# A change to a kernel

A Trainium2 kernel in raw Bass. Each change is traced through the code before it is run; then its result is given, and at the end why.

## The inputs

From the reference program:

~~~python
kernel_name = 'mk_flamingo_gated_d1_seqx_r8_8a1ce5'
~~~

The reference program's inputs, by name, type and shape:

~~~text
x: float32 [128, 64, 128]
ctx_1024: float32 [128, 64, 128]
g_xattn: float32 [1]
g_ffn: float32 [1]
L0_xattn_Wq: float32 [128, 128]
L0_xattn_Wk: float32 [128, 128]
L0_xattn_Wv: float32 [128, 128]
L0_xattn_Wp: float32 [128, 128]
L0_xattn_bp: float32 [128]
L0_ffn_gate_kernel: float32 [128, 8]
L0_ffn_w0_kernel: float32 [8, 128, 256]
L0_ffn_w1_kernel: float32 [8, 128, 256]
L0_ffn_wo_kernel: float32 [8, 256, 128]
~~~

## The kernel

This version passes the check below. Parts that the changes do not touch are left out, as marked.

~~~python
from contextlib import ExitStack
import concourse.bass as bass
from concourse import mybir
F32 = mybir.dt.float32
BF16 = mybir.dt.bfloat16
F32R = mybir.dt.float32r
U32 = mybir.dt.uint32
ALU = mybir.AluOpType
ACT = mybir.ActivationFunctionType
AX_X = mybir.AxisListType.X
P = 128
NB, S, D = 128, 64, 128
H, DH = 16, 8
NT = NB * S // P
PAIRS = H // 2
E, HID = 8, 256
ET = 2 * P
CAP = NT * P + ET
SPARE = E
ZROWS = E * CAP + SPARE * ET
ROW = D + 2
NET = 2 * NT * P // ET + E
NOWHERE = 2 * NT * P
EPS = 1e-5
SCALE = float(DH) ** -0.5
# ... lines 26 to 29 left out
class Tile:
    def __init__(self, unroll, turn, k):
        self.unroll, self.turn, self.k = unroll, turn, k
        self.val = k if turn is None else unroll * turn + k
    @property
    def lap(self):
        return self.k // self.unroll + (0 if self.turn is None else self.turn)
    def buf(self, n):
        return self.k % n
    def __add__(self, n):
        return Tile(self.unroll, self.turn, self.k + n)
class Pipeline:
    def __init__(self, tiles, behind, ahead, unroll, steady):
        self.tiles, self.unroll, self.steady = tiles, unroll, steady
        self.first, self.last = -ahead, tiles - 1 + behind
        self.turns = (tiles - ahead - steady) // unroll
    def at(self, step, off):
        turn, u = step
        if turn is None:
            return Tile(self.unroll, None, u + off) if 0 <= u + off < self.tiles else None
        return Tile(self.unroll, turn, self.steady + u + off)
    def run(self, eng, body):
        for t in range(self.first, self.steady):
            body((None, t))
        with eng.Fori(0, self.turns) as turn:
            for u in range(self.unroll):
# ... lines 56 to 62 stand in the diff
def wait_for(eng, sem, t, back=0, per=1, part=None):
    v = per * (t.val - back) + (per if part is None else part + 1)
    if isinstance(v, int) and v <= 0:
        return
    eng.wait_ge(sem, v)
def wait_slot(eng, sems, t, per, back=0):
    v = per * (t.lap + 1 - back // t.unroll)
    if isinstance(v, int) and v <= 0:
        return
    eng.wait_ge(sems[t.buf(t.unroll)], v)
def carry(eng):
    eng.nop(nofuse=True)
def flamingo_block(nc, A, out):
    with ExitStack() as ctx:
        def sb(name, shape, dt=F32):
            return ctx.enter_context(nc.sbuf_tensor(name, shape, dt))
        def ps(name, banks=1):
            return ctx.enter_context(nc.psum_tensor(name, [P, banks, 512] if banks > 1 else [P, 512], F32))
        def sem(name):
# ... lines 82 to 87 stand in the diff
        wT = sb("wT", [P, 4, D])
# ... lines 89 to 91 left out
        gcol = sb("gcol", [P, 2])
# ... lines 93 to 107 stand in the diff
        kvr = sb("kvr", [P, 2, 2 * D])
# ... lines 109 to 115 left out
        on = sb("on", [P, 2, D])
        oT = sb("oT", [P, 2, D])
        zp = sb("zp", [P, 4, 2, ROW])
# ... lines 119 to 137 stand in the diff
        psH = [ps("psH0", 2), ps("psH1", 2)]
        psX = ps("psX")
        psK = ps("psK")
        psO = ps("psO")
        psG = ps("psG")
        weights_in, experts_in, tiles_in = sem("weights_in"), sem("experts_in"), sem("tiles_in")
# ... lines 144 to 164 stand in the diff
        ntf = sb("ntf", [P, E])
# ... lines 166 to 184 left out
        count_ps, table_step, filled, e_const = sem("count_ps"), sem("table_step"), sem("filled"), sem("e_const")
# ... lines 186 to 189 left out
        lists, results = A["lists"], A["results"]
        x_d = A["x"].rearrange("b s d -> (b s) d").rearrange("(t p) d -> p t d", p=P)
        c_d = A["ctx_1024"].rearrange("b s d -> (b s) d").rearrange("(t p) d -> p t d", p=P)
        o_d = out.rearrange("b s d -> (b s) d").rearrange("(t p) d -> p t d", p=P)
        def one(ap, t):
            return ap[:, t.val, :] if isinstance(t.val, int) else ap[:, bass.ds(t.val, 1), :].squeeze(1)
# ... lines 196 to 207 left out
        with nc.Block() as block:
            @block.sync
            def _(sp):
                def load(t):
# ... lines 212 to 231 stand in the diff
                    sp.dma_start(wo[:, e, :, :], A["L0_ffn_wo_kernel"][e].rearrange("(k h) d -> h k d", k=2)).then_inc(experts_in, 16)
                sp.wait_ge(e_const, 5)
# ... lines 234 to 256 left out
                def combine_step(s):
                    if t := COMBINE.at(s, 0):
                        wait_for(sp, total_done, t, back=4)
                        carry(sp)
                        sp.dma_start(yy[:, t.buf(4), :, :, :].rearrange("p i j d -> p i (j d)"),
                                     r_d[:, bass.ds(t.val, 1), :, :].squeeze(1)).then_inc(y_in[t.buf(4)], 16)
                COMBINE.run(sp, combine_step)
            @block.tensor
# ... lines 265 to 270 stand in the diff
                pe.wait_ge(wT_sb, 2)
# ... lines 272 to 277 stand in the diff
                            if h == 0:
# ... lines 279 to 281 left out
                            for b in range(2):
                                for g in (2 * h, 2 * h + 1):
                                    r, c = slice(32 * g, 32 * g + 32), slice(b * S, (b + 1) * S)
                                    last = pe.matmul(psH[h][c, g % 2, 0:256], qT[r, t.buf(2), c], kmask[r, t.buf(2), :, c],
                                                     start=True, stop=False, skip_group_check=True)
                            last.then_inc(s_ps, 1)
                    def shift(h):
                        if t := ATTENTION.at(s, 1):
                            wait_for(pe, mx_done, t, per=2, part=h)
                            for g in (2 * h, 2 * h + 1):
                                last = pe.matmul(psH[h][:, g % 2, 0:256], minus[:, :],
# ... lines 293 to 295 left out
                    def turn(h):
                        if t := ATTENTION.at(s, 1):
                            wait_for(pe, exp_done, t, per=2, part=h)
                            for n in range(4):
                                o = 256 + n % 2 * P
                                last = pe.transpose(psH[h][:, n // 2, o:o + P], ex[:, t.buf(2), h, n * P:(n + 1) * P], ident[:, :])
                            last.then_inc(p_ps, 1)
# ... lines 303 to 309 stand in the diff
                            for b in range(2):
                                o = n % 4 * P + b * S
# ... lines 312 to 364 stand in the diff
                def experts_step(s):
                    if t := EXPERTS.at(s, 2):
                        wait_slot(pe, z_in, t, 16)
                        wait_for(pe, ez_sb, t, back=2)
                        for h in range(2):
                            last = pe.transpose(psZ[t.buf(2)][:, h * P:(h + 1) * P], zin[:, t.buf(8), h, 0:D], ident[:, :])
# ... lines 371 to 392 left out
            def _(act):
# ... lines 394 to 405 left out
                act.wait_ge(zero_ready, 3)
                def attention_step(s):
                    def exponentials(h):
# ... lines 409 to 426 stand in the diff
                        for b in range(2):
                            for c in range(2):
                                src = kvr[b * S:(b + 1) * S, t.buf(2), D:2 * D] \
# ... lines 430 to 436 stand in the diff
                        wait_for(act, xc_ps, t)
                        wait_for(act, kv_ps, t, back=2)
                        nc.scalar.copy(xcT[:, t.buf(2), :], psX[:, 0:2 * P]).then_inc(xc_sb, 1)
# ... lines 440 to 444 left out
                    if t := ATTENTION.at(s, -1):
                        wait_for(act, z_ps, t)
                        wait_for(act, lg_ps, t, back=2)
                        nc.scalar.copy(zTs[:, t.buf(2), :], psG[:, P:2 * P]).then_inc(z_sb, 1)
                    if t := ATTENTION.at(s, 3):
                        wait_for(act, q_ps, t)
# ... lines 451 to 459 stand in the diff
                    pad_list(act, e)
                def experts_step(s):
# ... lines 462 to 465 left out
                    if t := EXPERTS.at(s, 0):
                        wait_for(act, y_ps, t)
                        wait_slot(act, y_out, t, 32, back=8)
                        for h in range(2):
                            last = nc.scalar.activation(ys[:, t.buf(8), h, :], psY[t.buf(2)][:, h * D:(h + 1) * D], ACT.Copy,
                                                        scale=zin[:, t.buf(8), h, D + 1:D + 2])
                        last.then_inc(y_sb, 1)
                EXPERTS.run(act, experts_step)
                def combine_step(s):
                    if t := COMBINE.at(s, 0):
                        wait_for(act, total_done, t)
                        act.dma_start(o_c[:, bass.ds(t.val, 1), :, :].squeeze(1), xr_c[:, bass.ds(t.val, 1), :, :].squeeze(1)).then_inc(out_done, 16)
                COMBINE.run(act, combine_step)
                act.wait_ge(out_done, 16 * (NT // CHUNK))
# ... lines 480 to 497 stand in the diff
                            wait_for(dve, s_ps, t, per=2, part=h)
                            wait_for(dve, shift_ps, t, back=1, per=2, part=h)
# ... lines 500 to 507 stand in the diff
                        kv = psK[:, 0:2 * D].rearrange("p (a f) -> p a f", a=2)
                        cs = cosT[:, :].unsqueeze(1).broadcast_to([P, 2, D])
                        nc.vector.tensor_tensor(ropA[:, t.buf(2), :].rearrange("p (a f) -> p a f", a=2), kv, cs, ALU.mult)
                        swapped = psK[:, 0:2 * D].rearrange("p (a f o) -> p a f o", a=2, o=2)[:, :, :, ::-1]
                        sn = sinT[:, :].rearrange("p (f o) -> p f o", o=2).unsqueeze(1).broadcast_to([P, 2, D // 2, 2])
                        nc.vector.tensor_tensor(ropB[:, t.buf(2), :].rearrange("p (a f o) -> p a f o", a=2, o=2),
# ... lines 514 to 528 stand in the diff
                        o = psO[:, 0:PAIRS * VW].rearrange("p (h w) -> p h w", w=DH + 1)
                        nc.vector.reciprocal(rden[:, :], o[:, :, DH]).then_inc(rden_done, 1)
                        wait_for(dve, rden_done, t)
                        nc.vector.tensor_tensor(on[:, t.buf(2), :].rearrange("p (h w) -> p h w", w=DH), o[:, :, 0:DH],
                                                rden[:, :].unsqueeze(2).broadcast_to([P, H, DH]), ALU.mult).then_inc(on_done, 1)
                    if t := ATTENTION.at(s, 2):
                        wait_for(dve, kT_ps, t)
# ... lines 536 to 608 stand in the diff
                dve.wait_ge(table_step, 1)
                nc.vector.tensor_tensor(padrow[:, :], cnt[:, :], base[:, :], ALU.add).then_inc(table_step, 1)
# ... lines 611 to 630 left out
                dve.wait_ge(table_step, 11)
# ... lines 632 to 637 stand in the diff
                        wait_for(dve, b_ps, t, back=2)
                        nc.vector.tensor_copy(wcur[:, t.buf(2), :, :], w01[:, bass.ds(e, 1), :, :].squeeze(1)).then_inc(w_done, 1)
# ... lines 640 to 658 left out
            def _(pool):
                nc.gpsimd.memset(ident[:, :], 0.0).then_inc(ident_ready, 1)
                pool.wait_ge(ident_ready, 1)
# ... lines 662 to 668 stand in the diff
                pool.wait_ge(bias_ready, 1)
                nc.gpsimd.iota(iot[:, :], pattern=[[1, E]], base=0, channel_multiplier=0,
                               allow_small_or_imprecise_dtypes=True).then_inc(route_ready, 1)
# ... lines 672 to 684 left out
                nc.gpsimd.iota(pad[:, :, D:D + 1].bitcast(U32), pattern=[[0, 2], [0, 1]], base=NOWHERE, channel_multiplier=0).then_inc(e_const, 1)
                def attention_step(s):
# ... lines 687 to 739 stand in the diff
                        wait_for(pool, y_sb, t)
                        carry(pool)
# ... lines 742 to 758 left out
def kernel(**inputs):
# ... lines 760 to 765 left out
    for name, a in [(n, inputs[n]) for n in _INS] + list(shape_constants().items()):
        a = _np.ascontiguousarray(a)
        arrays[f"in_{name}_dram"] = a
        args[name] = nc.dram_tensor(f"in_{name}_dram", a.shape, _mybir.dt.from_np(a.dtype), kind="ExternalInput").ap()
    args["lists"] = nc.dram_tensor("lists", (ZROWS, ROW), F32, kind="Internal").ap()
    args["results"] = nc.dram_tensor("results", (2 * NT * P, D), F32, kind="Internal").ap()
# ... lines 772 to 775 left out
~~~

## The check

Each version is built for the chip and then run in the instruction-level simulator with its race detector on. The run must end, and the outputs must be finite and agree with the reference within bounds. A version can fail by a data race, a semaphore race, a deadlock, NaN or inf, wrong values, a read of memory that it has not written, or a refusal by the build. The simulator fills memory that was never written with NaN and refuses most reads of bytes that still belong to an earlier tile. The race detector takes semaphore waits and drains, with what follows from them, as order. Queue order serves between TensorE's matmuls and transposes, except in the row-tile case below; on another engine it does not order a compute instruction's write after an earlier compute instruction's read, whatever the distance. It also counts as data races, when nothing orders them, two engines on one PSUM bank and 32-partition quadrant, reads included; two matmuls from different row tiles of one tiling mode into one bank and quadrant; and two Pool instructions in which different Q7 cores both read or both write the same 16 partitions, the cores being counted from each operand's start partition. A wait on an engine's compute instruction covers its earlier compute instructions. Most reads of SBUF or PSUM bytes last written under another tensor's name are refused, padding included.

## Change 1, to the kernel above

~~~diff
--- before.py
+++ after.py
@@ -56,7 +56,7 @@
                 body((turn, u))
         for t in range(self.steady + self.unroll * self.turns, self.last + 1):
             body((None, t))
-ATTENTION = Pipeline(NT, behind=4, ahead=4, unroll=4, steady=9)
+ATTENTION = Pipeline(NT, behind=5, ahead=3, unroll=4, steady=9)
 EXPERTS = Pipeline(NET, behind=1, ahead=2, unroll=8, steady=10)
 CHUNK = 4
 COMBINE = Pipeline(NT // CHUNK, behind=0, ahead=0, unroll=4, steady=4)
@@ -82,6 +82,9 @@
             return ctx.enter_context(nc.semaphore(name))
         xres = sb("xres", [P, NT, D])
         cring = sb("cring", [P, 4, D])
+        xring = sb("xring", [P, 4, D])
+        xb = sb("xb", [P, 4, D])
+        x1r = sb("x1r", [P, 4, D])
         ident = sb("ident", [P, P])
         minus = sb("minus", [P, P], F32R)
         wnat = sb("wnat", [P, 4, D])
@@ -93,15 +96,18 @@
         tg = sb("tg", [P, 2])
         bp = sb("bp", [P, D])
         bpg = sb("bpg", [P, D])
-        mhalf = sb("mhalf", [P, 2])
-        gatew = sb("gatew", [P, D])
+        mhalf = sb("mhalf", [P, 4])
+        gatew = sb("gatew", [P, E])
+        gatec = sb("gatec", [P, E])
+        mean_of = sb("mean_of", [P, P])
+        wst, wmv = sb("wst", [P, 6]), sb("wmv", [P, 2])
         w01 = sb("w01", [P, E, 2, HID])
         wo = sb("wo", [P, E, 2, D])
         st1, st2 = sb("st1", [P, 2, 6]), sb("st2", [P, 2, 6])
-        mv1, mv2 = sb("mv1", [P, 4, 2]), sb("mv2", [P, 2, 2])
-        ve1, ve2 = sb("ve1", [P, 4]), sb("ve2", [P, 2, 1])
-        rs1, rs2 = sb("rs1", [P, 4]), sb("rs2", [P, 2, 1])
-        xn = sb("xn", [P, 2, D])
+        mv = sb("mv", [P, 2, 4, 2])
+        ve = sb("ve", [P, 2, 4])
+        rs = sb("rs", [P, 2, 4])
+        nmr = sb("nmr", [P, 2, 2])
         xcT = sb("xcT", [P, 2, 2 * D])
         ropA = sb("ropA", [P, 2, 2 * D])
         ropB = sb("ropB", [P, 2, 2 * D])
@@ -119,19 +125,19 @@
         zTs = sb("zTs", [P, 2, D])
         top = sb("top", [P, 4, 8])
         idx = sb("idx", [P, 4, 8], U32)
-        idf = sb("idf", [P, 2, 2, 2])
-        gap = sb("gap", [P, 2, 2])
-        egap = sb("egap", [P, 2, 2])
-        den2 = sb("den2", [P, 2])
-        rden2 = sb("rden2", [P, 2])
+        idf = sb("idf", [P, 4, 2])
+        gap = sb("gap", [P, 4])
+        gaps = sb("gaps", [P, 4])
+        egap = sb("egap", [P, 4])
+        den2 = sb("den2", [P, 4])
         iot = sb("iot", [P, E])
         base = sb("base", [P, E])
-        oh = sb("oh", [P, 2, 2, 2, E])
-        chosen = sb("chosen", [P, 2, 2, E], BF16)
-        before = sb("before", [P, 2, 2, E], BF16)
-        place = sb("place", [P, 2, E])
-        hit = sb("hit", [P, 2, 2, E])
-        dest = sb("dest", [P, 2, 2, 2], U32)
+        oh = sb("oh", [P, 4, 2, E])
+        chosen = sb("chosen", [P, 4, E], BF16)
+        before = sb("before", [P, 4, E], BF16)
+        place = sb("place", [P, 4, E])
+        hit = sb("hit", [P, 4, 2, E])
+        dest = sb("dest", [P, 4, 2], U32)
         tokid = sb("tokid", [P, NT, 2], U32)
         lower = sb("lower", [P, P], BF16)
         allone = sb("allone", [P, P], BF16)
@@ -144,21 +150,22 @@
         ident_ready, zero_ready, ones_ready = sem("ident_ready"), sem("zero_ready"), sem("ones_ready")
         minus_ready = sem("minus_ready")
         wT_ps, wT_sb, tanh_ready, bias_ready = sem("wT_ps"), sem("wT_sb"), sem("tanh_ready"), sem("bias_ready")
-        st1_done, mv1_done, ve1_done, rs1_done = sem("st1_done"), sem("mv1_done"), sem("ve1_done"), sem("rs1_done")
-        xn_done, xb_done, xc_ps, xc_sb = sem("xn_done"), sem("xb_done"), sem("xc_ps"), sem("xc_sb")
+        st1_done, mv1_done, ve_done, rs_done, nm_done = sem("st1_done"), sem("mv1_done"), sem("ve_done"), sem("rs_done"), sem("nm_done")
+        xb_done, xc_ps, xc_sb = sem("xb_done"), sem("xc_ps"), sem("xc_sb")
         q_ps, kv_ps, q_sb, rope_done = sem("q_ps"), sem("kv_ps"), sem("q_sb"), sem("rope_done")
         v9_done, kT_ps, k_sb = sem("v9_done"), sem("kT_ps"), sem("k_sb")
         s_ps, mx_done, shift_ps, exp_done = sem("s_ps"), sem("mx_done"), sem("shift_ps"), sem("exp_done")
         p_ps, p_sb, pv_ps, rden_done, on_done = sem("p_ps"), sem("p_sb"), sem("pv_ps"), sem("rden_done"), sem("on_done")
         oT_ps, oT_sb, attn_ps, x1_done = sem("oT_ps"), sem("oT_sb"), sem("attn_ps"), sem("x1_done")
-        st2_done, mv2_done, ve2_done, rs2_done = sem("st2_done"), sem("mv2_done"), sem("ve2_done"), sem("rs2_done")
+        st2_done, mv2_done, wq_step, gate_ps, gate_ready, wo_ready = sem("st2_done"), sem("mv2_done"), sem("wq_step"), sem("gate_ps"), sem("gate_ready"), sem("wo_ready")
         zn_done, z_ps, z_sb, lg_ps, lg_sb = sem("zn_done"), sem("z_ps"), sem("z_sb"), sem("lg_ps"), sem("lg_sb")
-        kvr_done, z2_done, top_done, idf_done = sem("kvr_done"), sem("z2_done"), sem("top_done"), sem("idf_done")
-        oh_done, gap_done, egap_done, chosen_done = sem("oh_done"), sem("gap_done"), sem("egap_done"), sem("chosen_done")
-        before_done, place_ps, den2_done, rden2_done = sem("before_done"), sem("place_ps"), sem("den2_done"), sem("rden2_done")
+        kvr_done, top_done, idf_done = sem("kvr_done"), sem("top_done"), sem("idf_done")
+        oh_done, gap_done, gaps_done, egap_done, chosen_done = sem("oh_done"), sem("gap_done"), sem("gaps_done"), sem("egap_done"), sem("chosen_done")
+        before_done, place_ps, den2_done = sem("before_done"), sem("place_ps"), sem("den2_done")
         weight_done, place_done, hit_done, dest_done = sem("weight_done"), sem("place_done"), sem("hit_done"), sem("dest_done")
         tok_done, route_ready, pad_ready, spare_out = sem("tok_done"), sem("route_ready"), sem("pad_ready"), sem("spare_out")
         row_out = [sem(f"row_out{i}") for i in range(4)]
+        x1_out = [sem(f"x1_out{i}") for i in range(4)]
         pad = sb("pad", [P, 2, ROW])
         cnt = sb("cnt", [P, E])
         ntu = sb("ntu", [P, 2, E], U32)
@@ -212,20 +219,27 @@
                     wait_for(sp, tiles_in, t, back=1, per=32)
                     carry(sp)
                     wait_for(sp, xc_ps, t, back=4)
+                    wait_for(sp, xb_done, t, back=4)
                     carry(sp)
-                    sp.dma_start(one(xres, t), one(x_d, t)).then_inc(tiles_in, 16)
+                    sp.dma_start(xring[:, t.buf(4), :], one(x_d, t)).then_inc(tiles_in, 16)
                     sp.dma_start(cring[:, t.buf(4), :], one(c_d, t)).then_inc(tiles_in, 16)
+                def keep(t):
+                    wait_for(sp, x1_done, t)
+                    carry(sp)
+                    sp.dma_start(one(xres, t), x1r[:, t.buf(4), :]).then_inc(x1_out[t.buf(4)], 16)
                 load(Tile(4, None, 0))
                 for n, w in enumerate(("L0_xattn_Wq", "L0_xattn_Wk", "L0_xattn_Wv", "L0_xattn_Wp")):
                     sp.dma_start(wnat[:, n, :], A[w]).then_inc(weights_in, 16)
                 load(Tile(4, None, 1))
-                sp.wait_ge(zero_ready, 3)
-                sp.dma_start(gatew[:, 0:E], A["L0_ffn_gate_kernel"]).then_inc(weights_in, 16)
-                for t in range(2, 4):
+                sp.dma_start(gatew[:, :], A["L0_ffn_gate_kernel"]).then_inc(weights_in, 16)
+                for t in range(2, 8):
                     load(Tile(4, None, t))
-                with sp.Fori(1, NT // 4) as turn:
+                with sp.Fori(2, NT // 4) as turn:
                     for u in range(4):
                         load(Tile(4, turn, u))
+                        keep(Tile(4, turn, u - 8))
+                for t in range(NT - 8, NT):
+                    keep(Tile(4, None, t))
                 sp.dma_start(w01[:, :, 0, :], A["L0_ffn_w0_kernel"].rearrange("e d h -> d e h")).then_inc(experts_in, 16)
                 sp.dma_start(w01[:, :, 1, :], A["L0_ffn_w1_kernel"].rearrange("e d h -> d e h")).then_inc(experts_in, 16)
                 for e in range(E):
@@ -265,6 +279,7 @@
             def _(pe):
                 pe.wait_ge(weights_in, 16 * 11)
                 pe.wait_ge(ident_ready, 2)
+                pe.wait_ge(wq_step, 3)
                 for n in range(4):
                     last = pe.transpose(psH[0][:, 0, n * D:(n + 1) * D], wnat[:, n, :], ident[:, :])
                 last.then_inc(wT_ps, 1)
@@ -272,6 +287,8 @@
                 pe.wait_ge(ones_ready, 1)
                 pe.wait_ge(minus_ready, 1)
                 pe.wait_ge(route_ready, 5)
+                pe.matmul(psG[:, 0:E], mean_of[:, :], gatew[:, :], start=True, stop=True).then_inc(gate_ps, 1)
+                pe.wait_ge(gate_ready, 1)
                 def attention_step(s):
                     def scores(h):
                         if t := ATTENTION.at(s, 1):
@@ -303,7 +320,7 @@
                     scores(0)
                     scores(1)
                     if t := ATTENTION.at(s, 0):
-                        wait_for(pe, v9_done, t, per=4)
+                        wait_for(pe, v9_done, t)
                         wait_for(pe, x1_done, t, back=1)
                         wait_for(pe, p_sb, t, per=2, part=1)
                         for n in range(PAIRS):
@@ -312,53 +329,51 @@
                                 last = pe.matmul(psO[b * S:(b + 1) * S, n * VW:n * VW + VPAD], pT[:, t.buf(2), n // 4, o:o + S],
                                                  v9[:, t.buf(4), b, n * VW:n * VW + VPAD], start=True, stop=True)
                         last.then_inc(pv_ps, 1)
-                    if (t := ATTENTION.at(s, -2)) and t.buf(2):
-                        q = t.buf(4) // 2
+                    if (t := ATTENTION.at(s, -2)) and t.buf(4) == 3:
                         wait_for(pe, chosen_done, t)
-                        wait_for(pe, before_done, t)
+                        wait_for(pe, before_done, t, back=1)
                         wait_for(pe, lg_sb, t)
-                        pe.matmul(psG[:, 384:384 + 2 * E], lower[:, :], chosen[:, q, :, :], start=True, stop=False)
-                        pe.matmul(psG[:, 384:384 + 2 * E], allone[:, :], before[:, q, :, :], start=False, stop=True).then_inc(place_ps, 2)
+                        pe.matmul(psG[:, 384:384 + 4 * E], lower[:, :], chosen[:, :, :], start=True, stop=False)
+                        pe.matmul(psG[:, 384:384 + 4 * E], allone[:, :], before[:, :, :], start=False, stop=True).then_inc(place_ps, 4)
                     shift(0)
                     if t := ATTENTION.at(s, 2):
                         wait_for(pe, kvr_done, t)
                         pe.transpose(psK[:, 256:384], kvr[:, t.buf(2), 0:D], ident[:, :]).then_inc(kT_ps, 1)
                     shift(1)
                     if t := ATTENTION.at(s, 3):
-                        wait_for(pe, xn_done, t)
                         wait_for(pe, tiles_in, t, per=32)
                         wait_for(pe, q_sb, t, back=1)
-                        pe.transpose(psX[:, 0:P], xn[:, t.buf(2), :], ident[:, :])
+                        pe.transpose(psX[:, 0:P], xring[:, t.buf(4), :], ident[:, :])
                         pe.transpose(psX[:, P:2 * P], cring[:, t.buf(4), :], ident[:, :]).then_inc(xc_ps, 1)
                     if t := ATTENTION.at(s, 0):
                         wait_for(pe, on_done, t)
                         pe.transpose(psO[:, 256:384], on[:, t.buf(2), :], ident[:, :]).then_inc(oT_ps, 1)
                     turn(0)
-                    if t := ATTENTION.at(s, 3):
-                        wait_for(pe, xc_sb, t)
-                        pe.matmul(psX[:, 2 * P:3 * P], wT[:, 0, :], xcT[:, t.buf(2), 0:P], start=True, stop=True).then_inc(q_ps, 1)
                     if t := ATTENTION.at(s, -1):
-                        wait_for(pe, zn_done, t)
+                        wait_for(pe, x1_done, t)
                         wait_for(pe, lg_sb, t, back=1)
-                        if (n := ATTENTION.at(s, -2)) and n.buf(2):
+                        if (n := ATTENTION.at(s, -2)) and n.buf(4) == 3:
                             wait_for(pe, place_done, n)
-                        pe.transpose(psG[:, P:2 * P], zp[:, t.buf(4), 0, 0:D], ident[:, :]).then_inc(z_ps, 1)
+                        pe.transpose(psG[:, P:2 * P], x1r[:, t.buf(4), :], ident[:, :]).then_inc(z_ps, 1)
                     if t := ATTENTION.at(s, 0):
                         wait_for(pe, oT_sb, t)
                         pe.matmul(psO[:, 384:512], oT[:, t.buf(2), :], wT[:, 3, :], start=True, stop=True).then_inc(attn_ps, 1)
                     turn(1)
+                    if t := ATTENTION.at(s, -1):
+                        wait_for(pe, z_sb, t)
+                        pe.matmul(psG[:, 256:256 + E], zTs[:, t.buf(2), :], gatec[:, :], start=True, stop=True).then_inc(lg_ps, 1)
                     if t := ATTENTION.at(s, 3):
+                        wait_for(pe, xc_sb, t)
+                        pe.matmul(psX[:, 2 * P:3 * P], wT[:, 0, :], xcT[:, t.buf(2), 0:P], start=True, stop=True).then_inc(q_ps, 1)
                         wait_for(pe, k_sb, t, back=1)
                         pe.matmul(psK[:, 0:2 * D], xcT[:, t.buf(2), P:2 * P], wT[:, 1:3, :], start=True, stop=True).then_inc(kv_ps, 1)
-                    if t := ATTENTION.at(s, -1):
-                        wait_for(pe, z_sb, t)
-                        pe.matmul(psG[:, 256:384], zTs[:, t.buf(2), :], gatew[:, :], start=True, stop=True).then_inc(lg_ps, 1)
                 ATTENTION.run(pe, attention_step)
                 pe.wait_ge(before_done, NT)
                 for n in (place_done, lg_sb, x1_done):
                     pe.wait_ge(n, NT)
-                pe.matmul(psG[:, 0:E], allone[:, :], before[:, 0, 0, :], start=True, stop=True).then_inc(count_ps, 1)
+                pe.matmul(psG[:, 0:E], allone[:, :], before[:, 0, :], start=True, stop=True).then_inc(count_ps, 1)
                 pe.wait_ge(experts_in, 16 * (2 + E))
+                pe.wait_ge(wo_ready, 1)
                 pe.wait_ge(table_step, 12)
                 for n, per in ((exp_done, 2), (p_sb, 2), (q_sb, 1), (k_sb, 1), (oT_sb, 1)):
                     pe.wait_ge(n, per * NT)
@@ -409,18 +424,26 @@
                         if t := ATTENTION.at(s, 1):
                             wait_for(act, shift_ps, t, per=2, part=h)
                             wait_for(act, p_ps, t, back=2, per=2)
+                            wait_for(act, rs_done, t + (0 if t.buf(2) else 1))
                             nc.scalar.activation(ex[:, t.buf(2), h, :].rearrange("p (g c) -> p g c", g=2), psH[h][:, :, 0:256],
-                                                 ACT.Exp, scale=SCALE).then_inc(exp_done, 1)
+                                                 ACT.Exp, scale=rs[:, t.buf(4) // 2, t.buf(2):t.buf(2) + 1]).then_inc(exp_done, 1)
                     def probabilities(h):
                         if t := ATTENTION.at(s, 1):
                             wait_for(act, p_ps, t, per=2, part=h)
                             wait_for(act, pv_ps, t, back=2)
                             nc.scalar.copy(pT[:, t.buf(2), h, :].rearrange("p (g c) -> p g c", g=2),
                                            psH[h][:, :, 256:512]).then_inc(p_sb, 1)
-                    if (t := ATTENTION.at(s, -2)) and t.buf(2):
-                        wait_for(act, gap_done, t)
+                    if (t := ATTENTION.at(s, -2)) and t.buf(4) == 3:
+                        wait_for(act, gaps_done, t)
                         wait_for(act, weight_done, t, back=4)
-                        nc.scalar.activation(egap[:, t.buf(4) // 2, :], gap[:, t.buf(4) // 2, :], ACT.Exp).then_inc(egap_done, 2)
+                        nc.scalar.activation(egap[:, :], gaps[:, :], ACT.Exp).then_inc(egap_done, 4)
+                    if t := ATTENTION.at(s, -4):
+                        o = t + (0 if t.buf(2) else 1)
+                        wait_for(act, nm_done, o)
+                        wait_slot(act, row_out, t, 32, back=4)
+                        nc.scalar.activation(zp[:, t.buf(4), :, 0:D], x1r[:, t.buf(4), :].unsqueeze(1).broadcast_to([P, 2, D]), ACT.Identity,
+                                             scale=rs[:, t.buf(4) // 2, 2 + t.buf(2):3 + t.buf(2)],
+                                             bias=nmr[:, t.buf(4) // 2, t.buf(2):t.buf(2) + 1]).then_inc(zn_done, 1)
                     if t := ATTENTION.at(s, 1):
                         wait_for(act, kvr_done, t)
                         wait_for(act, pv_ps, t, back=4)
@@ -430,7 +453,8 @@
                                     .rearrange("p (n c w) -> p n c w", c=2, w=DH)[:, :, c, :]
                                 dst = v9[c * S:(c + 1) * S, t.buf(4), b, 0:PAIRS * VW] \
                                     .rearrange("p (n c w) -> p n c w", c=2, w=DH + 1)[:, :, c, 0:DH]
-                                nc.scalar.copy(dst, src).then_inc(v9_done, 1)
+                                last = nc.scalar.copy(dst, src)
+                        last.then_inc(v9_done, 1)
                     exponentials(0)
                     exponentials(1)
                     if t := ATTENTION.at(s, 3):
@@ -451,9 +475,10 @@
                         wait_for(act, s_ps, t, back=2, per=2)
                         nc.scalar.copy(qT[:, t.buf(2), :], psX[:, 2 * P:3 * P]).then_inc(q_sb, 1)
                     probabilities(1)
-                    if t := ATTENTION.at(s, -1):
-                        nc.scalar.copy(zp[:, t.buf(4), 1, 0:D], zp[:, t.buf(4), 0, 0:D]).then_inc(z2_done, 1)
                 ATTENTION.run(act, attention_step)
+                act.wait_ge(experts_in, 16 * (2 + E))
+                every = wo[:, :, :, :].rearrange("p e k d -> p (e k d)")
+                nc.scalar.activation(every, every, ACT.Copy, scale=tg[:, 1:2]).then_inc(wo_ready, 1)
                 nc.scalar.activation(warm[:, :], tg[:, 0:1], ACT.Silu).then_inc(warm_done, 1)
                 act.wait_ge(table_step, 2)
                 for e in range(1, E, 2):
@@ -480,18 +505,25 @@
             @block.vector
             def _(dve):
                 nc.vector.memset(v9[:, :, :, :], 0.0).then_inc(zero_ready, 1)
-                nc.vector.memset(gatew[:, :], 0.0).then_inc(zero_ready, 1)
+                nc.vector.memset(mean_of[:, :], 1.0 / D).then_inc(zero_ready, 1)
                 nc.vector.memset(mhalf[:, :], -0.5).then_inc(zero_ready, 1)
                 dve.wait_ge(zero_ready, 3)
                 ones = v9[:, :, :, 0:PAIRS * VW].rearrange("p u b (n w) -> p (u b) n w", w=VW)
                 nc.vector.memset(ones[0:S, :, :, DH], 1.0)
                 nc.vector.memset(ones[S:P, :, :, VW - 1], 1.0).then_inc(ones_ready, 1)
                 dve.wait_ge(weights_in, 16 * 11)
+                nc.vector.bn_stats(wst[:, :], wnat[:, 0, :]).then_inc(wq_step, 1)
+                dve.wait_ge(wq_step, 1)
+                nc.vector.bn_aggr(wmv[:, :], wst[:, :]).then_inc(wq_step, 1)
+                dve.wait_ge(wq_step, 2)
+                nc.vector.tensor_scalar(wnat[:, 0, :], wnat[:, 0, :], wmv[:, 0:1], SCALE, ALU.subtract, ALU.mult).then_inc(wq_step, 1)
                 dve.wait_ge(tanh_ready, 1)
                 nc.vector.tensor_scalar(bpg[:, :], bp[:, :], tg[:, 0:1], None, ALU.mult).then_inc(bias_ready, 1)
                 dve.wait_ge(ident_ready, 2)
                 nc.vector.tensor_scalar(minus[:, :], ident[:, :], -1.0, None, ALU.mult).then_inc(minus_ready, 1)
                 dve.wait_ge(route_ready, 5)
+                dve.wait_ge(gate_ps, 1)
+                nc.vector.tensor_tensor(gatec[:, :], gatew[:, :], psG[:, 0:E], ALU.subtract).then_inc(gate_ready, 1)
                 def attention_step(s):
                     def maxima(h):
                         if t := ATTENTION.at(s, 1):
@@ -500,8 +532,7 @@
                             nc.vector.tensor_reduce(mx[:, 8 * h:8 * h + 8].rearrange("p (g n) -> p g n", g=2),
                                                     psH[h][:, :, 0:256].rearrange("p g (n k) -> p g n k", k=S),
                                                     AX_X, ALU.max).then_inc(mx_done, 1)
-                    pair = t if (t := ATTENTION.at(s, -2)) and t.buf(2) else None
-                    choice = t if (t := ATTENTION.at(s, -1)) and t.buf(2) else None
+                    batch = t if (t := ATTENTION.at(s, -2)) and t.buf(4) == 3 else None
                     if t := ATTENTION.at(s, 2):
                         wait_for(dve, kv_ps, t)
                         wait_for(dve, kvr_done, t, back=2)
@@ -514,15 +545,10 @@
                                                 swapped, sn, ALU.mult).then_inc(rope_done, 1)
                     maxima(0)
                     maxima(1)
-                    if t := ATTENTION.at(s, 3):
-                        wait_for(dve, rs1_done, t)
-                        wait_for(dve, xc_ps, t, back=2)
-                        nc.vector.tensor_scalar(xn[:, t.buf(2), :], one(xres, t), mv1[:, t.buf(4), 0:1],
-                                                rs1[:, t.buf(4):t.buf(4) + 1], ALU.subtract, ALU.mult).then_inc(xn_done, 1)
-                    if t := pair:
+                    if t := batch:
                         wait_for(dve, place_ps, t)
-                        nc.vector.tensor_tensor(place[:, :, :], psG[:, 384:384 + 2 * E].rearrange("p (u e) -> p u e", u=2),
-                                                base[:, :].unsqueeze(1).broadcast_to([P, 2, E]), ALU.add).then_inc(place_done, 2)
+                        nc.vector.tensor_tensor(place[:, :, :], psG[:, 384:384 + 4 * E].rearrange("p (u e) -> p u e", u=4),
+                                                base[:, :].unsqueeze(1).broadcast_to([P, 4, E]), ALU.add).then_inc(place_done, 4)
                     if t := ATTENTION.at(s, 0):
                         wait_for(dve, pv_ps, t)
                         wait_for(dve, oT_ps, t, back=2)
@@ -536,73 +562,61 @@
                         wait_for(dve, s_ps, t, back=2, per=2)
                         nc.vector.tensor_tensor(kmask[:, t.buf(2), :, :], psK[:, 256:384].unsqueeze(1).broadcast_to([P, 4, D]),
                                                 hmask[:, :].unsqueeze(2).broadcast_to([P, 4, D]), ALU.mult).then_inc(k_sb, 1)
-                    if t := ATTENTION.at(s, -1):
-                        wait_for(dve, rs2_done, t)
-                        wait_slot(dve, row_out, t, 32, back=4)
-                        nc.vector.tensor_scalar(zp[:, t.buf(4), 0, 0:D], one(xres, t), mv2[:, t.buf(2), 0:1],
-                                                rs2[:, t.buf(2), :], ALU.subtract, ALU.mult).then_inc(zn_done, 1)
-                    if t := pair:
-                        q, r = t.buf(4) // 2, slice(t.buf(4) - 1, t.buf(4) + 1)
+                    if t := batch:
                         wait_for(dve, egap_done, t)
-                        nc.vector.tensor_scalar(den2[:, :], egap[:, q, :], 1.0, None, ALU.add).then_inc(den2_done, 2)
+                        nc.vector.tensor_scalar(den2[:, :], egap[:, :], 1.0, None, ALU.add).then_inc(den2_done, 4)
                         wait_for(dve, place_done, t)
-                        nc.vector.tensor_tensor(hit[:, :, :, :], oh[:, q, :, :, :],
-                                                place[:, :, :].unsqueeze(2).broadcast_to([P, 2, 2, E]), ALU.mult).then_inc(hit_done, 2)
+                        nc.vector.tensor_tensor(hit[:, :, :, :], oh[:, :, :, :],
+                                                place[:, :, :].unsqueeze(2).broadcast_to([P, 4, 2, E]), ALU.mult).then_inc(hit_done, 4)
                         wait_for(dve, den2_done, t)
-                        nc.vector.reciprocal(rden2[:, :], den2[:, :]).then_inc(rden2_done, 2)
-                    if t := pair:
+                        for i in (3, 2, 1, 0):
+                            wait_slot(dve, row_out, t + -i, 32, back=4)
+                        nc.vector.reciprocal(zp[:, :, 0, D + 1], den2[:, :]).then_inc(weight_done, 2)
                         wait_for(dve, hit_done, t)
-                        for i in (1, 0):
-                            wait_slot(dve, row_out, t + -i, 32, back=4)
                         with nc.allow_low_precision(reason="a row's number: whole and below 2**24"):
-                            nc.vector.tensor_reduce(dest[:, q, :, :], hit[:, :, :, :], AX_X, ALU.add).then_inc(dest_done, 2)
-                        wait_for(dve, rden2_done, t)
-                        nc.vector.tensor_scalar(zp[:, r, 0, D + 1], rden2[:, :], tg[:, 1:2], None, ALU.mult).then_inc(weight_done, 1)
-                        nc.vector.scalar_tensor_tensor(out=zp[:, r, 1, D + 1], in0=rden2[:, :], scalar=tg[:, 1:2],
-                                                       in1=egap[:, q, :], op0=ALU.mult, op1=ALU.mult).then_inc(weight_done, 1)
-                    if (u := ATTENTION.at(s, 4)) and not u.buf(2):
+                            nc.vector.tensor_reduce(dest[:, :, :], hit[:, :, :, :], AX_X, ALU.add).then_inc(dest_done, 4)
+                        wait_for(dve, weight_done, t, back=2)
+                        nc.vector.tensor_tensor(zp[:, :, 1, D + 1], zp[:, :, 0, D + 1], egap[:, :], ALU.mult).then_inc(weight_done, 2)
+                    if (u := ATTENTION.at(s, 3)) and not u.buf(2):
                         wait_for(dve, tiles_in, u + 1, per=32)
                         wait_for(dve, mv1_done, u, back=1)
                         for t in (u, u + 1):
-                            carry(dve)
-                            nc.vector.bn_stats(st1[:, t.buf(2), :], one(xres, t)).then_inc(st1_done, 1)
+                            nc.vector.bn_stats(st1[:, t.buf(2), :], xring[:, t.buf(4), :]).then_inc(st1_done, 1)
                     if t := ATTENTION.at(s, 0):
                         wait_for(dve, attn_ps, t)
                         wait_for(dve, xb_done, t)
-                        nc.vector.tensor_tensor(one(xres, t), psO[:, 384:512], one(xres, t), ALU.add).then_inc(x1_done, 1)
-                    if (u := ATTENTION.at(s, 4)) and not u.buf(2):
+                        wait_for(dve, zn_done, t, back=4)
+                        wait_slot(dve, x1_out, t, 16, back=4)
+                        nc.vector.tensor_tensor(x1r[:, t.buf(4), :], psO[:, 384:512], xb[:, t.buf(4), :], ALU.add).then_inc(x1_done, 1)
+                    if (u := ATTENTION.at(s, 3)) and not u.buf(2):
                         for t in (u, u + 1):
                             wait_for(dve, st1_done, t)
-                            carry(dve)
-                            nc.vector.bn_aggr(mv1[:, t.buf(4), :], st1[:, t.buf(2), :]).then_inc(mv1_done, 1)
+                            wait_for(dve, nm_done, t + (0 if t.buf(2) else 1), back=8)
+                            nc.vector.bn_aggr(mv[:, t.buf(4) // 2, t.buf(2), :], st1[:, t.buf(2), :]).then_inc(mv1_done, 1)
                     if t := ATTENTION.at(s, 0):
                         wait_for(dve, x1_done, t)
-                        carry(dve)
-                        nc.vector.bn_stats(st2[:, t.buf(2), :], one(xres, t)).then_inc(st2_done, 1)
+                        nc.vector.bn_stats(st2[:, t.buf(2), :], x1r[:, t.buf(4), :]).then_inc(st2_done, 1)
                     if t := ATTENTION.at(s, -1):
                         wait_for(dve, lg_ps, t)
-                        carry(dve)
                         nc.vector.max(top[:, t.buf(4), :], psG[:, 256:256 + E]).then_inc(top_done, 1)
                     if t := ATTENTION.at(s, 0):
                         wait_for(dve, st2_done, t)
-                        carry(dve)
-                        nc.vector.bn_aggr(mv2[:, t.buf(2), :], st2[:, t.buf(2), :]).then_inc(mv2_done, 1)
+                        wait_for(dve, nm_done, t + (0 if t.buf(2) else 1), back=4)
+                        nc.vector.bn_aggr(mv[:, t.buf(4) // 2, 2 + t.buf(2), :], st2[:, t.buf(2), :]).then_inc(mv2_done, 1)
                     if t := ATTENTION.at(s, -1):
                         wait_for(dve, top_done, t)
-                        carry(dve)
                         nc.vector.max_index(idx[:, t.buf(4), :], top[:, t.buf(4), :], psG[:, 256:256 + E]).then_inc(lg_sb, 1)
-                    if t := choice:
-                        q, r = t.buf(4) // 2, slice(t.buf(4) - 1, t.buf(4) + 1)
-                        wait_for(dve, egap_done, t, back=4)
-                        nc.vector.tensor_tensor(gap[:, q, :], top[:, r, 1], top[:, r, 0], ALU.subtract).then_inc(gap_done, 2)
+                    if (t := ATTENTION.at(s, -1)) and t.buf(4) == 3:
+                        wait_for(dve, gaps_done, t, back=4)
+                        nc.vector.tensor_tensor(gap[:, :], top[:, :, 1], top[:, :, 0], ALU.subtract).then_inc(gap_done, 4)
                         wait_for(dve, lg_sb, t)
-                        nc.vector.tensor_copy(idf[:, q, :, :], idx[:, r, 0:2]).then_inc(idf_done, 2)
+                        nc.vector.tensor_copy(idf[:, :, :], idx[:, :, 0:2]).then_inc(idf_done, 4)
                         wait_for(dve, idf_done, t)
-                        nc.vector.tensor_tensor(oh[:, q, :, :, :], iot[:, :].unsqueeze(1).unsqueeze(1).broadcast_to([P, 2, 2, E]),
-                                                idf[:, q, :, :].unsqueeze(3).broadcast_to([P, 2, 2, E]), ALU.is_equal).then_inc(oh_done, 2)
+                        nc.vector.tensor_tensor(oh[:, :, :, :], iot[:, :].unsqueeze(1).unsqueeze(1).broadcast_to([P, 4, 2, E]),
+                                                idf[:, :, :].unsqueeze(3).broadcast_to([P, 4, 2, E]), ALU.is_equal).then_inc(oh_done, 4)
                         wait_for(dve, oh_done, t)
-                        wait_for(dve, place_ps, t, back=4)
-                        nc.vector.tensor_tensor(chosen[:, q, :, :], oh[:, q, :, 0, :], oh[:, q, :, 1, :], ALU.add).then_inc(chosen_done, 2)
+                        wait_for(dve, before_done, t, back=4)
+                        nc.vector.tensor_tensor(chosen[:, :, :], oh[:, :, 0, :], oh[:, :, 1, :], ALU.add).then_inc(chosen_done, 4)
                 ATTENTION.run(dve, attention_step)
                 dve.wait_ge(count_ps, 1)
                 nc.vector.tensor_copy(cnt[:, :], psG[:, 0:E]).then_inc(table_step, 1)
@@ -632,6 +646,8 @@
                 nc.vector.tensor_tensor(table[:, 1, :], tfl[:, 1, :], first_row[:, :], ALU.add).then_inc(table_step, 1)
                 dve.wait_ge(table_step, 12)
                 dve.wait_ge(experts_in, 16 * (2 + E))
+                for n in x1_out:
+                    dve.wait_ge(n, 16 * (NT // 4))
                 def experts_step(s):
                     if t := EXPERTS.at(s, 2):
                         e = expert(dve, t)
@@ -662,7 +678,7 @@
                 nc.gpsimd.affine_select(out=ident[:, :], in_=ident[:, :], compare_op=ALU.not_equal, fill=1.0, base=0,
                                         pattern=[[-1, P]], channel_multiplier=1).then_inc(ident_ready, 1)
                 nc.gpsimd.memset(allone[:, :], 1.0).then_inc(route_ready, 1)
-                nc.gpsimd.memset(before[:, :, :, :], 0.0).then_inc(route_ready, 1)
+                nc.gpsimd.memset(before[:, :, :], 0.0).then_inc(route_ready, 1)
                 pool.wait_ge(route_ready, 2)
                 pool.wait_ge(zero_ready, 3)
                 pool.wait_ge(ones_ready, 1)
@@ -687,53 +703,60 @@
                     if t := ATTENTION.at(s, 2):
                         wait_for(pool, rope_done, t)
                         wait_for(pool, kT_ps, t, back=2)
-                        wait_for(pool, v9_done, t, back=2, per=4)
+                        wait_for(pool, v9_done, t, back=2)
                         nc.gpsimd.tensor_tensor(kvr[:, t.buf(2), :], ropA[:, t.buf(2), :], ropB[:, t.buf(2), :],
                                                 ALU.add).then_inc(kvr_done, 1)
-                    if t := ATTENTION.at(s, -4):
-                        pair = t + (0 if t.buf(2) else 1)
-                        wait_for(pool, dest_done, pair)
-                        wait_for(pool, weight_done, pair)
-                        wait_for(pool, tok_done, pair)
-                        wait_for(pool, z2_done, t)
+                    if (t := ATTENTION.at(s, -2)) and t.buf(4) == 3:
+                        src = tokid[:, t.val - 3:t.val + 1, :] if isinstance(t.val, int) else tokid[:, bass.ds(t.val - 3, 4), :]
+                        for i in (3, 2, 1, 0):
+                            wait_slot(pool, row_out, t + -i, 32, back=4)
+                        carry(pool)
+                        nc.gpsimd.tensor_copy(zp[:, :, :, D].bitcast(U32), src).then_inc(tok_done, 4)
+                        wait_for(pool, place_ps, t)
+                        wait_for(pool, before_done, t, back=1)
+                        nc.gpsimd.tensor_tensor(before[:, 0, :], before[:, 3, :], chosen[:, 3, :], ALU.add).then_inc(before_done, 1)
+                    if t := ATTENTION.at(s, 3):
+                        wait_for(pool, tiles_in, t, per=32)
+                        wait_for(pool, x1_done, t, back=4)
+                        nc.gpsimd.tensor_tensor(xb[:, t.buf(4), :], xring[:, t.buf(4), :], bpg[:, :], ALU.add).then_inc(xb_done, 1)
+                    if t := ATTENTION.at(s, -5):
+                        end = t + (3 - t.buf(4))
+                        wait_for(pool, dest_done, end)
+                        wait_for(pool, weight_done, end)
+                        wait_for(pool, tok_done, end)
+                        wait_for(pool, zn_done, t)
                         carry(pool)
                         for j in range(2):
                             nc.gpsimd.indirect_dma_start(
-                                lists, bass.IndirectOffsetOnAxis(ap=dest[:, t.buf(4) // 2, t.buf(2), j:j + 1], axis=0),
+                                lists, bass.IndirectOffsetOnAxis(ap=dest[:, t.buf(4), j:j + 1], axis=0),
                                 zp[:, t.buf(4), j, :], None).then_inc(row_out[t.buf(4)], 16)
-                    if t := ATTENTION.at(s, 3):
-                        wait_for(pool, xn_done, t)
-                        nc.gpsimd.tensor_tensor(one(xres, t), one(xres, t), bpg[:, :], ALU.add).then_inc(xb_done, 1)
-                    if (t := ATTENTION.at(s, -2)) and t.buf(2):
-                        r = slice(t.buf(4) - 1, t.buf(4) + 1)
-                        src = tokid[:, t.val - 1:t.val + 1, :] if isinstance(t.val, int) else tokid[:, bass.ds(t.val - 1, 2), :]
-                        for i in (1, 0):
-                            wait_slot(pool, row_out, t + -i, 32, back=4)
-                        carry(pool)
-                        nc.gpsimd.tensor_copy(zp[:, r, :, D].bitcast(U32), src).then_inc(tok_done, 2)
-                    if (t := ATTENTION.at(s, 4)) and not t.buf(2):
-                        r = slice(t.buf(4), t.buf(4) + 2)
-                        wait_for(pool, mv1_done, t + 1)
-                        wait_for(pool, xn_done, t, back=3)
-                        carry(pool)
-                        nc.gpsimd.tensor_scalar(ve1[:, r], mv1[:, r, 1], EPS, None, ALU.add).then_inc(ve1_done, 2)
-                        wait_for(pool, ve1_done, t + 1)
-                        nc.gpsimd.tensor_tensor(rs1[:, r], ve1[:, r], mhalf[:, :], ALU.pow).then_inc(rs1_done, 2)
-                    if t := ATTENTION.at(s, 0):
-                        wait_for(pool, mv2_done, t)
-                        carry(pool)
-                        nc.gpsimd.tensor_scalar(ve2[:, t.buf(2), :], mv2[:, t.buf(2), 1:2], EPS, None, ALU.add).then_inc(ve2_done, 1)
-                        wait_for(pool, ve2_done, t)
-                        wait_for(pool, zn_done, t, back=2)
-                        nc.gpsimd.tensor_tensor(rs2[:, t.buf(2), :], ve2[:, t.buf(2), :], mhalf[:, 0:1], ALU.pow).then_inc(rs2_done, 1)
-                    if (t := ATTENTION.at(s, -1)) and t.buf(2):
-                        q = t.buf(4) // 2
+                    t, u = ATTENTION.at(s, 0), ATTENTION.at(s, 3)
+                    if (t and t.buf(2)) or (u and not u.buf(2)):
+                        b = t.buf(4) // 2 if t else u.buf(4) // 2
+                        r = slice(0 if u else 2, 4 if t else 2)
+                        if u:
+                            wait_for(pool, mv1_done, u + 1)
+                            wait_for(pool, exp_done, u + 1, back=4, per=2)
+                        if t:
+                            wait_for(pool, mv2_done, t)
+                            wait_for(pool, zn_done, t, back=4)
+                        nc.gpsimd.tensor_scalar(ve[:, b, r], mv[:, b, r, 1], EPS, None, ALU.add).then_inc(ve_done, 2)
+                        wait_for(pool, ve_done, u + 1 if u else t, back=0 if u else -4)
+                        nc.gpsimd.tensor_tensor(rs[:, b, r], ve[:, b, r], mhalf[:, r], ALU.pow).then_inc(rs_done, 2)
+                        if t:
+                            wait_for(pool, rs_done, t, back=-4)
+                            nc.gpsimd.scalar_tensor_tensor(out=nmr[:, b, :], in0=mv[:, b, 2:4, 0], scalar=-1.0,
+                                                           in1=rs[:, b, 2:4], op0=ALU.mult, op1=ALU.mult).then_inc(nm_done, 2)
+                    if (t := ATTENTION.at(s, -1)) and t.buf(4) == 3:
+                        wait_for(pool, gap_done, t)
+                        wait_for(pool, egap_done, t, back=4)
+                        wait_for(pool, rs_done, t, back=-4)
+                        nc.gpsimd.tensor_tensor(gaps[:, :].rearrange("p (b i) -> p b i", b=2), gap[:, :].rearrange("p (b i) -> p b i", b=2),
+                                                rs[:, :, 2:4], ALU.mult).then_inc(gaps_done, 4)
                         wait_for(pool, chosen_done, t)
-                        wait_for(pool, before_done, t, back=2)
-                        nc.gpsimd.tensor_tensor(before[:, q, 1, :], before[:, q, 0, :], chosen[:, q, 0, :], ALU.add).then_inc(before_done, 1)
-                        wait_for(pool, before_done, t, back=1)
-                        wait_for(pool, place_ps, t, back=2)
-                        nc.gpsimd.tensor_tensor(before[:, 1 - q, 0, :], before[:, q, 1, :], chosen[:, q, 1, :], ALU.add).then_inc(before_done, 1)
+                        for i in range(3):
+                            wait_for(pool, before_done, t, back=4 - i)
+                            nc.gpsimd.tensor_tensor(before[:, i + 1, :], before[:, i, :], chosen[:, i, :], ALU.add).then_inc(before_done, 1)
                 ATTENTION.run(pool, attention_step)
                 def experts_step(s):
                     if t := EXPERTS.at(s, -1):
~~~

### Trace

1. Hunks in order.
- ATTENTION becomes behind=5, ahead=3.
- New buffers: rings xring, xb, x1r (4 slots each), gatec, mean_of, wst/wmv; merged mv/ve/rs, nmr; routing buffers widened from pairs to batches of 4.
- Semaphores: xn/z2/rden2/rs2 families go; ve_done, rs_done, nm_done, wq_step, gate_ps, gate_ready, wo_ready, gaps_done, x1_out[4] arrive.
- SP: `load` fills xring and waits on xb_done; `keep` stores x1r to xres.
- PE: gate mean in psG; v9_done counts 1 per tile; place for 4 tiles; transposes read xring and x1r.
- ACT: Exp scale from rs, egap batch, zn on ACT, wo scaled in place.
- DVE: Wq centred, gatec, batch routing, bn_stats from xring, x1 into x1r.
- DVE experts prelude: waits on x1_out. Pool: before, tok, xb, rows, rs/nmr, gaps.

2. Pipeline. NT=64, so first=-3, last=68, turns=(64-3-9)//4=13. The steady steps are 9..60; offset 3 reaches tile 63 and offset -5 starts at tile 4. The tail runs 61..68, where -5 gives 63. Bounds hold.

3. Weights. DVE does bn_stats, bn_aggr and tensor_scalar on `wnat[:, 0, :]` with wq_step waits of 1 and 2 between them, and PE waits for 3. The subtraction is over the input axis of Wq, since wT is the transpose, so W(x-mean) results. SCALE sits in the weight and rs comes as the Exp scale, one value per query partition. The values agree.

4. Gate. `mean_of` is covered for PE by ones_ready, which follows zero_ready 3. PE writes psG[:, 0:E], DVE reads it after gate_ps 1, and PE waits gate_ready 1 before touching psG again. Could the prelude form a cycle? wq_step comes before DVE's tanh_ready wait, and minus_ready before its gate_ps wait, so no printed cycle exists. The wT copies are left out.

5. rs counts. Pool acts on odd s. s=-3 (u=0, b=0) gives ve_done=rs_done=2; s=-1 gives 4; s=1 (t=1, u=4, b=0) gives 6; generally s+5. The wait `u + 1` gives s+5. At s=61, u is None and back=-4 gives 66=s+5. nm_done after s is s+1, which matches ACT's o+1. Exp of tile 0 waits rs_done 2. Overwriting rs[:,0,0:2] at s=1 waits exp_done 2*(5-4)+2=4, tile 1's two halves. Closed.

6. mv reuse. For u=8, nm_done back=8 asks 9-8+1=2, set in Pool step 1, which also read u=4's entries. For u=4 the wait is skipped. The order then comes from DVE's pv_ps(0) at step 0, through exp(0) and rs_done 2, to Pool's step -3 read. Ordered.

7. gaps at s=4 waits rs_done 3+4+1=8, Pool's step 3 value. Does the rs write at s=5 race with that earlier Pool read? The ve_done wait between them covers the gaps instruction, so it does not.

8. Batch routing. Tile 3: before_done reaches 3 at step 4; PE at step 5 waits for 3 and chosen_done 4. Pool then waits place_ps 4 and adds the fourth increment. DVE's batch at step 5 needs egap from ACT's step 5 start, which needs gaps from Pool step 4. Rows of tile 0 leave at step 5; the zp slot is reused by ACT at step 8 after row_out. No cycle.

9. x1r. DVE's write of tile t waits zn_done(t-4) and the x1_out slot. PE's transpose read of t-4 is before lg_ps(t-4), on which DVE has waited. The bn_stats into st2 is covered by st2_done. Keep(t-4) follows load(t+4), which needs xc_ps(t) and xb_done(t), both from step t-3. It advances. In the SP loop, turn=2,u=0 gives keep val 0, slot (-8)%4=0; slots total 16*16=256, as DVE waits.

10. xring. Readers of tile v are PE's transpose (xc_ps), Pool's xb (xb_done) and DVE's `nc.vector.bn_stats(st1[:, t.buf(2), :], xring[:, t.buf(4), :])` (st1_done). The writer for v+4 is `load`, whose whole body is printed: tiles_in(t-1), xc_ps(t-4), xb_done(t-4). Is st1 implied by any of these?
Load(4) waits tiles_in 128, xc_ps 1, xb_done 1. xc_ps 1 is PE step -3 and needs only tiles_in(0) and the prelude. xb_done 1 is Pool step -3 and needs tiles_in(0); Pool's `wait_for(pool, mv1_done, u + 1)` stands after that xb in the same step. tiles_in carries only the DMA loads. DVE reads slot 0 in its step -3, after its own prelude and tiles_in(1), and nothing in SP waits on that read.

11. Odd v checked. Load(5) waits xb_done 2, Pool step -2, which comes after mv1_done 2 in step -3, so both reads are covered. It comes after load(4) has already been issued, so it does not help slot 0.

12. Middle trip, even v=20, load(24), slot 0. xb(20) is in Pool step 17, after rope_done(19) and x1_done(16). The rope is at the head of DVE step 17; bn_stats(20) is later in that step. PE's xc_ps(20) in step 17 follows shift(1), which waits mx_done(18), again before bn_stats(20). The preceding keep(15) waits x1_done(15), which is earlier still. The read is uncovered in steady state too, at each even tile. Tile 60 is the last even tile and has no successor.

13. Remaining. wo: ACT waits experts_in, scales in place, and PE waits wo_ready; further readers of wo may be in left-out lines. The GPSIMD operands are SBUF only. DVE's gatec takes one PSUM input.

14. Forecast: waits complete, shapes and values agree, and no cycle was found. The fault met first is the SP DMA into xring slot 0 for tile 4 against DVE's bn_stats of tile 0. The wait that used to pass through xn_done and rs1 is gone and nothing replaces it. The missing order holds on every schedule, so a data race is the expected report.

Verdict before the run: it fails with a data race (chance of passing: 6 in 100).

### Result

The version was refused by the build.

~~~text
ValueError: I-5373: Engine Pool is invalid for TensorScalarPtr instruction. Must be DVE. A scalar_tensor_tensor runs only on the Vector engine (DVE), and the compiler refuses the program. Use nc.vector.scalar_tensor_tensor
  line 674, in flamingo_block: @block.gpsimd
  line 760, in _: ATTENTION.run(pool, attention_step)
  line 53, in run: body((None, t))
  line 748, in attention_step: nc.gpsimd.scalar_tensor_tensor(out=nmr[:, b, :], in0=mv[:, b, 2:4, 0], scalar=-1.0,
~~~

## Trying a fix

The message refuses `nc.gpsimd.scalar_tensor_tensor(out=nmr[:, b, :]...` at line 748: on engine Pool this instruction is invalid, and only DVE has it. The change added it to form -mean*rs after Pool's pow. Step 13 of the trace checked only memory spaces there. A repair can give the same product with operations that Pool already uses, without moving nm_done: a `tensor_scalar` by -1.0 before the pow, then a `tensor_tensor` by rs. The rs_done wait covers the earlier negation. No other Pool `scalar_tensor_tensor` is printed. Steps 10 and 12 found a second fault, hidden by the refusal: `load` overwrites xring with no wait on the even tile's bn_stats. `load` therefore needs st1_done of tile t-4.

~~~diff
--- before.py
+++ after.py
@@ -221,4 +221,5 @@
                     wait_for(sp, xc_ps, t, back=4)
                     wait_for(sp, xb_done, t, back=4)
+                    wait_for(sp, st1_done, t, back=4)
                     carry(sp)
                     sp.dma_start(xring[:, t.buf(4), :], one(x_d, t)).then_inc(tiles_in, 16)
@@ -741,4 +742,5 @@
                             wait_for(pool, mv2_done, t)
                             wait_for(pool, zn_done, t, back=4)
+                            nc.gpsimd.tensor_scalar(nmr[:, b, :], mv[:, b, 2:4, 0], -1.0, None, ALU.mult)
                         nc.gpsimd.tensor_scalar(ve[:, b, r], mv[:, b, r, 1], EPS, None, ALU.add).then_inc(ve_done, 2)
                         wait_for(pool, ve_done, u + 1 if u else t, back=0 if u else -4)
@@ -746,6 +748,5 @@
                         if t:
                             wait_for(pool, rs_done, t, back=-4)
-                            nc.gpsimd.scalar_tensor_tensor(out=nmr[:, b, :], in0=mv[:, b, 2:4, 0], scalar=-1.0,
-                                                           in1=rs[:, b, 2:4], op0=ALU.mult, op1=ALU.mult).then_inc(nm_done, 2)
+                            nc.gpsimd.tensor_tensor(nmr[:, b, :], nmr[:, b, :], rs[:, b, 2:4], ALU.mult).then_inc(nm_done, 2)
                     if (t := ATTENTION.at(s, -1)) and t.buf(4) == 3:
                         wait_for(pool, gap_done, t)
~~~

The negation follows mv2_done and the zn_done wait that frees nmr, and rs_done orders the product after it, so the count of nm_done stays. Load(4) asks st1_done 1, which needs only loads 0 and 1 and the prelude; load(24) asks 21, reached in DVE step 17 without it. No cycle arises. What remains is a fault in the left-out lines or in the rest of the large change, which the refusal would have hidden. Chance of passing: 77 in 100.

The patched version passed the check.

The run confirms that the build accepts `tensor_scalar` and `tensor_tensor` on Pool in place of the refused operation, and that the values hold; the patched version was not run on a chip. The patch cures the fault and keeps `nmr` on Pool, at the price of one more instruction there. DVE could also form the product. No run tested the `st1_done` wait alone, so its need is not proven.

## Why change 1 failed

An instruction has to exist on the engine that is asked to run it, wherever its operands lie. The rule comes from the message; the Trainium skill's VectorE page names `scalar_tensor_tensor` among the Vector engine's instructions. Before the change, its printed use stood on `nc.vector`.

On a chip. The build refuses this version, so no program exists and nothing reaches a chip.

The trace in hindsight. Step 13 went wrong: "The GPSIMD operands are SBUF only" tested the memory of the operands and never whether Pool has the instruction. Step 5 counted `nm_done` from that very line and took its legality for granted. The printed code gave a cue: the old `scalar_tensor_tensor` stood on `nc.vector`, and the diff added the first printed one on `nc.gpsimd`. That contrast calls for a check, though the rule itself is known from the message.

The race of steps 10 to 12 was never reached by a run. By the printed waits it looks real, and the patched version orders it with `wait_for(sp, st1_done, t, back=4)` in `load`. Step 14 wrongly placed it first, because a build refusal comes before any simulation. Its account of a lost wait also misses what protected x: each tile had its own slot of `xres`, and the four-slot `xring` brought in the reuse.

Step 12 also names the wrong last even tile: with NT=64 it is 62, not 60. The uncovered reads end at tile 58, because tiles 60 and 62 both have no successor in their slots.

To carry over. When a change puts an operation on an engine where the kernel has not used it before, check that the engine has that instruction, not only that its operands lie in legal memory. Do this before ranking any race, since a build refusal is met first.
